# A change to a kernel

A Trainium2 kernel in raw Bass. Each change is traced through the code before it is run; then its result is given, and at the end why.

## The inputs

From the reference program:

~~~python
kernel_name = 'mk_gnn_preln_d1_gnn_r8_5a9f36'
_drawn_inputs = setup_inputs
def setup_inputs(seed: int=0):
    np.random.seed(seed)
    _w = jnp.asarray
    def _rec_inputs():
        import jax
        import jax.numpy as jnp
        _gk = jax.random.key(seed)
        x = -0.000202 + 1 * jax.random.normal(jax.random.fold_in(_gk, 1), (6250, 64), jnp.float32)
        src = jax.random.randint(jax.random.fold_in(_gk, 2), (200000,), 0, 6250, jnp.int32)
        dst = jax.random.randint(jax.random.fold_in(_gk, 3), (200000,), 0, 6250, jnp.int32)
        _o = jnp.argsort(dst, stable=True)
        src = src[_o]
        dst = dst[_o]
        return (x, src, dst)
    x, src, dst = _rec_inputs()
    def _L0_gnn_setup():
        import jax, jax.numpy as jnp
        import numpy as np
        N_NODES = 12500
        N_EDGES = 200000
        D = 64
        def _ngcf_conv(x, W1, W2, src, dst, n_nodes):
            ones = jnp.ones(src.shape[0], dtype=x.dtype)
            deg_out = jnp.clip(jax.ops.segment_sum(ones, src, num_segments=n_nodes), 1.0)
            deg_in = jnp.clip(jax.ops.segment_sum(ones, dst, num_segments=n_nodes), 1.0)
            norm = jax.lax.rsqrt(deg_out[src] * deg_in[dst])
            h_src = x[src]
            h_dst = x[dst]
            msg = (h_src @ W1 + h_src * h_dst @ W2) * norm[:, None]
            agg = jax.ops.segment_sum(msg, dst, num_segments=n_nodes)
            return x @ W1 + agg
        key = jax.random.key(seed)
        ks = jax.random.split(key, 8)
        s = 1.0 / np.sqrt(D)
        return {'x': jax.random.normal(ks[0], (N_NODES, D), dtype=jnp.float32), 'edge_src': jax.random.randint(ks[1], (N_EDGES,), 0, N_NODES, dtype=jnp.int32), 'edge_dst': jax.random.randint(ks[2], (N_EDGES,), 0, N_NODES, dtype=jnp.int32), 'W1_1': jax.random.normal(ks[3], (D, D), dtype=jnp.float32) * s, 'W2_1': jax.random.normal(ks[4], (D, D), dtype=jnp.float32) * s, 'W1_2': jax.random.normal(ks[5], (D, D), dtype=jnp.float32) * s, 'W2_2': jax.random.normal(ks[6], (D, D), dtype=jnp.float32) * s}
    _L0_gnn_all = _L0_gnn_setup()
    _L0_gnn_in = {k: v for k, v in _L0_gnn_all.items() if k in ('W1_1', 'W2_1', 'W1_2', 'W2_2')}
    del _L0_gnn_all
    return {'x': x, 'src': src, 'dst': dst, 'L0_gnn_W1_1': _L0_gnn_in['W1_1'], 'L0_gnn_W2_1': _L0_gnn_in['W2_1'], 'L0_gnn_W1_2': _L0_gnn_in['W1_2'], 'L0_gnn_W2_2': _L0_gnn_in['W2_2']}
def setup_inputs(seed=0):
    import zlib
    import numpy as np
    out = dict(_drawn_inputs(seed))
    spreads = {}
    factors = {}
    for name, (base, spread) in spreads.items():
        noise = np.random.default_rng([zlib.crc32(name.encode()), seed]).standard_normal(out[name].shape)
        drawn = base * np.exp(spread * noise) if base else spread * noise
        out[name] = jnp.asarray(drawn.astype(out[name].dtype))
    for name, factor in factors.items():
        out[name] = (out[name] * factor).astype(out[name].dtype)
    return out
~~~

## The kernel

This version passes the check below. Parts that the changes do not touch are left out, as marked.

~~~python
from contextlib import ExitStack
import concourse.bass as bass
from concourse import mybir
from concourse.alu_op_type import AluOpType as ALU
ACT = mybir.ActivationFunctionType
DT = mybir.dt
F32, I32, U32, I16, U16, U8 = DT.float32, DT.int32, DT.uint32, DT.int16, DT.uint16, DT.uint8
BF16, E4, E5, F32R = DT.bfloat16, DT.float8e4, DT.float8e5, DT.float32r
X_AXIS = mybir.AxisListType.X
N = 6250
E = 200000
D = 64
P = 128
NT = 49
# ... lines 15 to 19 left out
EPAIRS = HEAD * NHEAD + 2 * P
# ... lines 21 to 23 left out
EC = 1565
EDGE_CUTS = (0, 253, 581, 909, 1237, 1565)
NB = 13
BLOCK_TILES = [[0]] + [[2 * n - 1, 2 * n] for n in range(1, NB)]
# ... lines 28 to 36 stand in the diff
LAG = 10
# ... lines 38 to 43 stand in the diff
    return (hi & ~15) + 4 * (hi & 3) + ((hi >> 2) & 3)
class Line:
    def __init__(self, sem):
        self.sem, self.count, self.steps, self.seen = sem, 0, [], {}
        self.fast = None
    def after(self, *marks):
        for sem, value in marks:
            if self.seen.get(sem.name, 0) < value:
                self.seen[sem.name] = value
                self.steps.append(lambda e, s=sem, v=value: e.wait_ge(s, v))
    def do(self, fn):
        self.count += 1
        self.steps.append(lambda e: fn(e).then_inc(self.sem, 1))
        return (self.sem, self.count)
    def plain(self, fn):
        self.steps.append(fn)
    def dma(self, chan, fn):
        chan.count += 16
        self.steps.append(lambda e: fn(e).then_inc(chan.sem, 16))
        return (chan.sem, chan.count)
    def begin_general(self):
        self.fast, self.steps = self.steps, []
    def run(self, e, flag, flag_mark):
        for step in self.fast:
            step(e)
        e.wait_ge(*flag_mark)
        general = e.value_load(flag, min_val=0, max_val=1)
        with e.If(general):
            for step in self.steps:
                step(e)
# ... lines 74 to 76 left out
def ngcf_program(nc, x, srcp, headp, dstp, pairs, w11, w21, w12, w22, out):
    ctx = ExitStack()
    sb = lambda name, shape, dt: ctx.enter_context(nc.sbuf_tensor(name, shape, dt))
    sem = lambda name: ctx.enter_context(nc.semaphore(name))
# ... lines 81 to 100 stand in the diff
    rring = sb("rring", [P, 2, WIN], I16)
    krow = sb("krow", [P, 4, WIN], I16)
    scratch = sb("scratch", [P, 13312], U8)
# ... lines 104 to 107 left out
    identb = sb("identb", [P, P], BF16)
    identf = sb("identf", [P, P], F32)
    WA = [sb(f"WA_{i}", [P, D], F32) for i in range(2)]
    WB = [sb(f"WB_{i}", [P, D], F32) for i in range(2)]
    WQ = [sb(f"WQ_{i}", [P, 2 * D], F32) for i in range(2)]
    ones = sb("ones", [P, 1], BF16)
    g2 = sb("g2", [P, TILES], I32)
    nb1 = sb("nb1", [P, TILES], F32)
    rb = sb("rb", [P, TILES], F32)
    hbias = sb("hbias", [P, 2], F32)
    acch = sb("acch", [P, TILES], F32)
    blk = sb("blk", [P, TILES], I32)
    base = sb("base", [P, TILES], F32)
    acc2 = sb("acc2", [P, TILES], F32)
    off = sb("off", [P, TILES], I32)
    small = sb("small", [P, 11, NT], F32)
    chk = sb("chk", [P, 32], F32)
    onef = sb("onef", [P, 1], F32)
    flag = sb("flag", [1, 1], I32)
    def cut(t, start, nbytes, dt, p=P):
        return t[0:p, start:start + nbytes].bitcast(dt)
    def over(name, at, n):
# ... lines 130 to 159 stand in the diff
    eo = 4 * EC + 36 * EDGE_MAX
    hist = x1bytes[0:64, eo:eo + 640].bitcast(I32)
    digit = x1bytes[0:64, 4 * EC:4 * EC + 2560].bitcast(I32).rearrange("p (d c) -> p d c", d=4)
    pb = [ctx.enter_context(nc.psum_tensor(f"pb{i}", [P, 512], F32)) for i in range(3)]
    acc = [ctx.enter_context(nc.psum_tensor(f"acc{i}", [P, 512], F32)) for i in range(2)]
    pq = ctx.enter_context(nc.psum_tensor("pq", [P, 512], F32))
    pt = ctx.enter_context(nc.psum_tensor("pt", [P, 512], F32))
    pk = ctx.enter_context(nc.psum_tensor("pk", [P, 512], F32))
    sqjunk = yl[:, 0, 0:D].bitcast(F32)
    ch_h, ch_s0, ch_s1, ch_x, ch_w = (chan("d_" + n) for n in ("h", "s0", "s1", "x", "w"))
# ... lines 170 to 176 stand in the diff
                           (WQ[l], 0, 0, wa), (WQ[l], 1, 64, wa)):
            m_w = SP.dma(ch_w, lambda e, t=t, h=h, c=c, w=w: e.dma_start(t[halves[h], c:c + 64], w))
    PO.do(lambda e: e.iota(g2[:, 0:1], [[0, 1]], base=2 * P * (TILES - 1), channel_multiplier=2))
# ... lines 180 to 186 left out
        DVE.do(lambda e, t=t: e.memset(t[0:64, 64:128], 0.0))
# ... lines 188 to 196 left out
    DVE.do(lambda e: e.tensor_scalar(nb1[:, :], g2[:, :], -1.0, 0.5, op0=ALU.mult, op1=ALU.add))
# ... lines 198 to 200 left out
    def count_heads(lo, hi):
        AC.after(m_h, v_bias, v_hb)
        for s in range(lo, hi):
# ... lines 204 to 208 left out
        m = AC.do(lambda e: e.activation(blk[:, lo:hi], acch[:, lo:hi], ACT.Relu, bias=hbias[:, 0:1], scale=-0.5))
        for s in range(lo, hi):
            a_blk[s] = m
    def bases(lo, hi):
        DVE.after(a_blk[lo])
        m = DVE.do(lambda e: e.tensor_scalar(base[:, lo:hi], blk[:, lo:hi], float(HEAD), HEAD / 2.0, op0=ALU.mult, op1=ALU.add))
        for s in range(lo, hi):
# ... lines 216 to 221 left out
    def gather_block(s):
# ... lines 223 to 225 left out
        m_l2[s] = PO.dma(ch_l2[s % 2], lambda e: e.indirect_dma_start(
            l2ring[:, s % 2, :], None, dst_rows, bass.IndirectOffsetOnAxis(ap=blk[:, s:s + 1], axis=0)))
    def count_block(s):
# ... lines 229 to 232 left out
        a_off[s] = AC.do(lambda e: e.activation(off[:, s:s + 1], acc2[:, s:s + 1], ACT.Identity,
                                                bias=base[:, s:s + 1], scale=-0.5))
    def gather_edges(s):
# ... lines 236 to 238 left out
        m_el[s] = PO.dma(ch_el[s % 4], lambda e: e.indirect_dma_start(
            elring[:, s % 4, :, :].rearrange("p w c -> p (w c)"), None, pairs,
            bass.IndirectOffsetOnAxis(ap=off[:, s:s + 1], axis=0)))
    def rel(s):
# ... lines 243 to 245 left out
        a_rr[s] = AC.do(lambda e: e.activation(rring[:, s % 2, :], elring[:, s % 4, :, 1], ACT.Relu,
                                               bias=rb[:, s:s + 1], scale=-1.0))
    def key_rows(s):
# ... lines 249 to 251 left out
        v_krow[s] = DVE.do(lambda e: e.scalar_tensor_tensor(krow[:, s % 4, :], rring[:, s % 2, :], -8192.0,
                                                            elring[:, s % 4, :, 0], op0=ALU.mult, op1=ALU.add))
# ... lines 254 to 293 left out
    def in_clip(n):
        t0, t1 = BLOCK_NODES[n][0], BLOCK_NODES[n][-1] + 1
# ... lines 296 to 301 left out
    def in_scale_b(n):
        t0, t1 = BLOCK_NODES[n][0], BLOCK_NODES[n][-1] + 1
# ... lines 304 to 306 left out
    def edge_codes(i):
        a, b = EDGE_CUTS[i], EDGE_CUTS[i + 1]
        w = b - a
        s_, t0, t1, el, dg, fv, q, val = S[:, a:b], *(t[:, 0:w] for t in et[:7])
# ... lines 311 to 320 left out
        v3 = DVE.do(lambda e: e.scalar_tensor_tensor(el, t0, 1065353216.0, t1, op0=ALU.add, op1=ALU.add))
# ... lines 322 to 332 left out
        lo, hi = edge_words(i)
# ... lines 334 to 345 left out
    def edge_matmuls(i):
        w = EDGE_CUTS[i + 1] - EDGE_CUTS[i]
        lo, hi = edge_words(i)[0], ecode[i % 2][:, 16 * w:24 * w + 8]
# ... lines 349 to 351 left out
        for c in range(w):
            f = lambda e, c=c: e.matmul(pb[i % 2][0:64, 0:64], lo[:, c, :].bitcast(E5), hi[:, 8 * c:8 * c + 16].bitcast(E5),
# ... lines 354 to 356 left out
            else:
                PE.plain(f)
    def hist_copy(i):
        AC.after(t_hist[i])
        a_hist_bank[i % 2] = a_hist[i] = AC.do(lambda e: e.activation(hist[:, 32 * i:32 * i + 32], pb[i % 2][0:64, 0:32], ACT.Copy, scale=65536.0))
    dout, din, rout, rin, t_a, t_b, t_c, mean, var, rstd, rslot = (small[:, i, :] for i in range(11))
    a_root = [None]
    def root(src, mark, t0=0, t1=NT):
        AC.after(mark)
        if v_inv[0]:
            AC.after(v_inv[0])
        a_root[0] = AC.do(lambda e: e.activation(t_a[:, t0:t1], src[:, t0:t1], ACT.Sqrt))
    v_inv = [None]
    def inverse(src, dst, t0=0, t1=NT):
        a, b, c, s_, d = (t[:, t0:t1] for t in (t_a, t_b, t_c, src, dst))
# ... lines 372 to 378 left out
        m = DVE.do(lambda e: e.scalar_tensor_tensor(c, c, -0.5, s_, op0=ALU.mult, op1=ALU.mult))
        DVE.after(m)
        v_inv[0] = DVE.do(lambda e: e.scalar_tensor_tensor(d, c, 1.5, b, op0=ALU.add, op1=ALU.mult))
        return v_inv[0]
    def rsqrt(src, dst, mark):
        root(src, mark)
        return inverse(src, dst)
# ... lines 386 to 403 left out
    def norm_mean(loaded):
        DVE.after(loaded)
        m = DVE.do(lambda e: e.tensor_reduce(mean, xrv, axis=X_AXIS, op=ALU.add))
        DVE.after(m)
        return DVE.do(lambda e: e.tensor_single_scalar(mean, mean, -1.0 / D, op=ALU.mult))
    a_sq, a_h, t_ht = {}, {}, {}
    def norm_square(t, m):
# ... lines 411 to 413 left out
        a_sq[t] = AC.do(lambda e: e.activation(sqjunk, xrv[:, t, :], ACT.Square, bias=mean[:, t:t + 1],
                                               accum_out=var[:, t:t + 1]))
    def norm_scale_a():
        DVE.after(a_sq[NT - 1])
        root(var, DVE.do(lambda e: e.tensor_scalar(var, var, 1.0 / D, EPS, op0=ALU.mult, op1=ALU.add)))
    def norm_scale_b():
        DVE.after(inverse(var, rstd))
# ... lines 421 to 427 stand in the diff
    def block_cols(n):
        return slice(256 * (n - 1), 256 * n) if n else slice(24 * P, 25 * P)
    def h_transpose(n):
        tiles = BLOCK_NODES[n]
        firsts = [tiles[0], tiles[2]] if n else [NT - 2]
        q = len(a_xx0)
        bank = tbank[q % 3]
        PE.after(p_ident, a_h[tiles[-1]])
        if q >= 3:
            PE.after(a_xx0[list(a_xx0)[q - 3]])
        for i, q in enumerate(firsts):
            t_ht[n] = PE.do(lambda e, i=i, q=q: e.transpose(bank[:, P * i:P * i + P], hh[:, D * q:D * q + P], identf[:, :]))
        w = P * len(firsts)
        AC.after(t_ht[n])
        a_xx0[n] = AC.do(lambda e: e.activation(xx[:, block_cols(n)], bank[:, 0:w], ACT.Copy))
# ... lines 443 to 449 stand in the diff
        return DVE.do(lambda e: e.tensor_sub(o[:, :, 64:128], f, o[:, :, 0:64].bitcast(F32)))
    def bcast(v, tiles):
        return v[:, tiles[0]:tiles[0] + len(tiles)].unsqueeze(2).to_broadcast([P, len(tiles), D])
# ... lines 453 to 463 stand in the diff
        m = DVE.do(lambda e: e.tensor_copy(swapped(rslot, "p (m b a) -> p m a b"), swapped(rout, "p (m a b) -> p m a b")))
        DVE.after(m, a_h[NT - 1])
# ... lines 466 to 489 stand in the diff
    K32, P1, P2, EL, KK, EH, QQ = (prep[:, i, :] for i in range(7))
    def prepare(n):
        s0, w = BLOCK_TILES[n][0], sum(GROUPS[s] for s in BLOCK_TILES[n])
        c = lambda t: t[:, 0:w]
        ts = lambda o, in_, c0, c1, o0, o1: DVE.do(lambda e: e.tensor_scalar(c(o), c(in_), c0, c1, op0=o0, op1=o1))
        last = BLOCK_TILES[n - 1][-1] if n else None
        DVE.after(v_key[n], p_ident)
        if n:
            DVE.after(v_code[last])
# ... lines 499 to 512 left out
    def code_steps(s):
        n = 0 if s == 0 else (s + 1) // 2
        o = P * BLOCK_TILES[n].index(s)
        g = GROUPS[s]
        lo, hi = code_buffer(s)
        low_done = [None]
        def pick(y, which, e_):
            for k in range(4):
                m = DVE.do(lambda e, k=k: e.scalar_tensor_tensor(y[:, k, 0:g], which[:, o:o + g], float(k), e_[:, o:o + g].bitcast(F32),
                                                                 op0=ALU.is_equal, op1=ALU.mult))
            return m
        def low_words():
# ... lines 525 to 528 left out
            if s == 0:
                DVE.after(t_hist[3])
            elif s == 2:
# ... lines 532 to 537 stand in the diff
                low_done[0] = DVE.do(lambda e, j=j, op=op, k=k: e.tensor_scalar(
                    lo[:, 0:g, j:32:8].rearrange("p g k -> p k g"), yl[:, :, 0:g], k, 0x20202020, op0=op, op1=ALU.bitwise_and))
        def high_words():
            DVE.after(pick(yh, QQ, EH))
            for j in range(4):
                op, k = (ALU.logical_shift_left, 5 - 2 * j) if j <= 2 else (ALU.logical_shift_right, 1)
                nk = 4 if j == 0 else 3
                v_code[s] = DVE.do(lambda e, j=j, op=op, k=k, nk=nk: e.tensor_scalar(
                    hi[:, 0:g, j:j + 4 * nk - 3:4].rearrange("p g k -> p k g"), yh[:, 0:nk, 0:g], k, 0x60606060,
                    op0=op, op1=ALU.bitwise_and))
        return low_words, high_words
    def codes(s):
        for step in code_steps(s):
            step()
    bank_use = [0]
    bank_free = a_hist_bank
    t_applied, m_spill = {}, {}
    def a_block(n):
        return Asm if n == 0 else Abuf[n % 2]
    def build_banks(n):
        todo = []
        for i, s in enumerate(BLOCK_TILES[n]):
            for g0 in range(0, GROUPS[s], PER_BANK):
                todo.append((i, s, g0, min(PER_BANK, GROUPS[s] - g0)))
        return todo
    def build(n, item):
# ... lines 564 to 569 left out
        lo, hi = code_buffer(s)
        for g in range(ng):
            f = lambda e, g=g: e.matmul(pb[b][:, NT * g:NT * g + NT], lo[:, g0 + g, :].bitcast(E5),
                                        hi[:, g0 + g, :].bitcast(E5)[:, 0:NT], start=True, stop=True)
            if g == ng - 1:
                t_built[s] = PE.do(f)
            else:
                PE.plain(f)
        AC.after(t_built[s])
        if n >= 3:
            AC.after(t_applied[n - 2], m_spill[n - 2])
        o = a_block(n).bitcast(U16)[:, :, P * i + g0:P * i + g0 + ng].rearrange("p h g -> p g h")
        bank_free[b] = AC.do(lambda e: e.activation(o, pb[b][:, 0:NT * ng].rearrange("p (g h) -> p g h", h=NT),
                                                    ACT.Copy, scale=16384.0))
        a_built[n] = bank_free[b]
# ... lines 585 to 618 stand in the diff
            main(i + 1)
        def lows(a, b):
            for i in range(a, b - 1, 2):
                low(i, 0)
                low(i + 1, 1)
# ... lines 624 to 641 stand in the diff
    ch_r = [chan(f"d_r{i}") for i in range(2)]
    m_res = {}
    def lin_a(k, n, layer):
        bank, uv, w = acc[k % 2], UV[k % 2], P * len(BLOCK_NODES[n])
        up, down = slice(0, 64), slice(64, 128)
        parts = [(up, down, slice(0, 256)), (down, up, slice(256, 512))] if n else [(down, up, slice(0, P))]
        AC.after(t_applied[n + 100 * layer])
        if k >= 1:
            AC.after(v_s[k - 1])
        a_t[k] = AC.do(lambda e: e.activation(T[down, 0:w], bank[down, 0:w], ACT.Copy))
# ... lines 652 to 654 left out
        for s_, _, c in parts:
            v_s[k] = DVE.do(lambda e, s_=s_, c=c: e.tensor_add(uv[s_, c], bank[up, c], T[down, c]))
# ... lines 657 to 659 left out
    def lin_b(k, n, layer):
# ... lines 661 to 666 left out
        for i in range(len(BLOCK_NODES[n])):
            w = (WA if n and i < 2 else WB)[layer]
            PE.plain(lambda e, i=i, w=w: e.matmul(pq[:, 64 * i:64 * i + 64], UV[k % 2][:, P * i:P * i + P], w[:, :],
# ... lines 670 to 674 left out
        else:
            t_lin[k] = PE.do(lambda e: e.matmul(pq[:, 256:256 + D], xx[:, x0:x0 + P], WQ[layer][:, D:2 * D], start=True, stop=True))
    def lin_c(k, n, layer):
        tiles = BLOCK_NODES[n]
        nt = len(tiles)
        v3 = lambda t: t[:, 0:D * nt].rearrange("p (t d) -> p t d", d=D)
# ... lines 681 to 683 left out
        m = DVE.do(lambda e: e.scalar_tensor_tensor(v3(tmp), v3(pq[:, 0:256]), 1.0 if layer else 512.0, bcast(rin, tiles), op0=ALU.mult, op1=ALU.mult))
# ... lines 685 to 687 left out
        if n:
            halved = lambda t: t[:, 0:256].rearrange("p (h i d) -> p h i d", h=2, d=D)
            q = pq[:, 256:512].rearrange("p (i h d) -> p h i d", h=2, d=D)
            v_hp[k] = DVE.do(lambda e: e.tensor_add(halved(hp), halved(tmp), q))
        else:
            v_hp[k] = DVE.do(lambda e: e.tensor_add(hp[:, 0:D], tmp[:, 0:D], pq[:, 256:256 + D]))
        if layer:
            DVE.after(v_hp[k], m_res[k])
            if k - NB >= 2:
                DVE.after(m_out[k - 2])
            v_out[k] = DVE.do(lambda e: e.tensor_add(otile[:, k % 2, 0:D * nt], hp[:, 0:D * nt], xres[:, k % 2, 0:D * nt]))
            prev_split[0] = v_out[k]
            SP.after(v_out[k])
            t0 = tiles[0]
            m_out[k] = SP.dma(ch_o[k % 2], lambda e: e.dma_start(
                out[:, D * t0:D * (t0 + nt)], otile[:, k % 2, 0:D * nt]))
            return
        f = v3(xf)
        DVE.after(v_hp[k])
        m = DVE.do(lambda e: e.scalar_tensor_tensor(f, v3(hp), 0.0, bcast(rout, tiles), op0=ALU.max, op1=ALU.mult))
        mk = split_hidden(tiles, f, m)
        prev_split[0] = mk
        for t in tiles:
            v_x2[t] = mk
    def lin_relu(k, n):
# ... lines 713 to 715 left out
        if n:
            a_h1[k] = AC.do(lambda e: e.activation(h1p[:, :].rearrange("p (i h d) -> p h i d", h=2, d=D), hp[:, :].rearrange("p (h i d) -> p h i d", h=2, d=D), ACT.Relu))
        else:
            a_h1[k] = AC.do(lambda e: e.activation(h1p[:, 0:P].rearrange("p (b d) -> p b d", b=2),
                                                   hp[:, 0:D].unsqueeze(1).to_broadcast([P, 2, D]), ACT.Relu))
    def lin_d(k, n):
        tiles = BLOCK_NODES[n]
# ... lines 723 to 732 left out
        a_xx[n] = AC.do(lambda e: e.activation(xx[:, block_cols(n)], pt[:, 0:w], ACT.Copy))
    def load_residual(k, n):
        tiles = BLOCK_NODES[n]
        nt = len(tiles)
        if k == NB:
            SP.after(a_sign[TILES - 1])
        if k - NB >= 2:
            SP.after(v_out[k - 2])
        m_res[k] = SP.dma(ch_r[k % 2], lambda e: e.dma_start(
# ... lines 742 to 761 stand in the diff
    def widen(q):
        j, c = divmod(q, CHUNKS)
        if j == NB:
            return
# ... lines 766 to 772 stand in the diff
            ready += [t_built[TILES - 1]] + ([t_applied[L1_ORDER[-1]]] if q == 3 else [])
        DVE.after(*ready)
# ... lines 775 to 781 stand in the diff
        n, k = L2_ORDER[j], NB + j
        w = P * len(BLOCK_NODES[n])
        PE.after(v_wide[q], a_wide[q])
        if c == 0:
            PE.after(v_s[k - 2])
# ... lines 787 to 793 stand in the diff
            else:
                PE.plain(f)
        t_applied[n + 100] = t_chunk[q]
    flag_mark = []
    def check_graph():
        kall = room[:, 0:TILES * WIN].rearrange("p (s w) -> p s w", w=WIN)
        dn = room[:, 3264:3264 + 2 * (CHECK + 1)].bitcast(I32)
        scrap = elring[:, :, :, :].rearrange("p a b c -> p (a b c)").bitcast(U8)
        ch_c = chan("d_c")
        SP.after(t_built[TILES - 1], *[m_keep[s] for s in range(TILES - 4, TILES)])
        SP.dma(ch_c, lambda e: e.dma_start(kall.rearrange("p s w -> p (s w)"), keep))
        rows = bass.AP(dstp.tensor, 0, [[CHECK, P], [1, CHECK + 1]])
        m = SP.dma(ch_c, lambda e: e.dma_start(dn, rows))
# ... lines 807 to 835 left out
        flag_mark.append(DVE.do(lambda e: e.tensor_single_scalar(flag[:, :], chk[0:1, 5:6], 0.5, op=ALU.is_gt)))
# ... lines 837 to 851 left out
    sq_list = list(range(NT))
# ... lines 853 to 861 left out
    m_mean = norm_mean(m_x)
# ... lines 863 to 897 left out
    m_scale = norm_scale_b()
    for t in range(NT):
        norm_apply(t, m_scale)
# ... lines 901 to 933 left out
    codes(2)
    m_rout = inverse(dout, rout)
    split_input(m_rout)
# ... lines 937 to 943 stand in the diff
        if prev is not None:
            lin_a(prev[0], prev[1], 0)
        if n == NB - 1:
            checking = check_graph()
            next(checking)
        if 0 < n < NB - 2:
            in_scale_a(n + 2)
        banks = [] if n == NB - 1 else build_banks(n + 1) if n else build_banks(1)[13:]
        if 0 < n < NB - 1:
# ... lines 953 to 960 stand in the diff
                    if banks:
                        build(n + 1, banks.pop(0))
            if n == 1 and j in (2, 22):
# ... lines 964 to 966 left out
            if j == 4 and prev is not None:
                lin_b(prev[0], prev[1], 0)
                lin_c(prev[0], prev[1], 0)
            if j == 5 and 0 < n < NB - 1:
                high_words()
            if j == 6 and 0 < n < NB - 3:
                row(BLOCK_TILES[n + 3][0])
                row(BLOCK_TILES[n + 3][1])
            if j == 10 and n + 4 < NB:
                search(BLOCK_TILES[n + 4][0])
            if j == 8 and prev is not None:
                lin_relu(prev[0], prev[1])
            if j == 13 and prev is not None:
                lin_d(prev[0], prev[1])
            if j == 14 and n + 4 < NB:
                search(BLOCK_TILES[n + 4][1])
            if j == 16 and n + 2 < NB:
                prepare(n + 2)
                codes(BLOCK_TILES[n + 2][0])
                if 0 < n < NB - 2:
                    in_scale_b(n + 2)
            if j == 18 and n + 3 < NB:
                key_transpose(n + 3)
                key_store(n + 3)
            if n == NB - 1 and j == 5:
                load_residual(NB, L2_ORDER[0])
                load_residual(NB + 1, L2_ORDER[1])
                widen(0)
                widen(1)
                widen(2)
# ... lines 997 to 1002 stand in the diff
        k = NB + j
        layer = 1 if j else 0
        lin_a(prev[0], prev[1], layer)
        for c in range(CHUNKS):
            products(CHUNKS * j + c)
            if c == 2:
                lin_b(prev[0], prev[1], layer)
                lin_c(prev[0], prev[1], layer)
                if j and k + 1 < 2 * NB:
                    load_residual(k + 1, L2_ORDER[j + 1])
# ... lines 1013 to 1023 left out
    for c in ch_o + ch_sp + ch_keep:
        SP.after((c.sem, c.count))
    v_flag, = flag_mark
    lines = [PE, DVE, AC, PO, SP]
# ... lines 1028 to 1033 left out
    zo = lambda a, n, dt: cut(zone, a, n, dt)
    Tn = zo(0, 4 * EC, I32)
    field = zo(6272, 16 * EC, F32).rearrange("p (c k) -> p c k", k=4)
    hot = zo(31328, 2 * NB * 512, BF16)
    count = zo(44640, 2 * NB * 512, I16)
# ... lines 1039 to 1044 left out
    xt = x1bytes[:, 4 * EC:4 * EC + 4 * NT * D].bitcast(F32).rearrange("p (t d) -> p t d", d=D)
    sums = [pb[0], pb[1], pb[2], acc[0], acc[1], pt, pk]
    ch_f = chan("d_f")
    q_pe, q_dve, q_own, q_idx, q_row, q_got = (sem("q_" + n) for n in ("pe", "dve", "own", "idx", "row", "got"))
# ... lines 1049 to 1054 stand in the diff
        AC.after((AC.sem, AC.count))
        m = AC.do(lambda e: e.activation(dup, src.unsqueeze(2).to_broadcast([P, nt, 2, D]), ACT.Relu))
        PE.after(m)
        for i in range(nt):
            m = PE.do(lambda e, i=i: e.transpose(pq[:, P * i:P * i + P], T[:, P * i:P * i + P], identf[:, :]))
        AC.after(m)
        AC.do(lambda e: e.activation(gx[:, 512 * b:512 * b + P * nt], pq[:, 0:P * nt], ACT.Copy))
    def passed(e, s, value=1):
        e.wait_ge(s, value)
        e.sem_clear(s)
# ... lines 1065 to 1071 stand in the diff
    for t in range(NT):
        norm_square(t, m_mean)
# ... lines 1074 to 1084 stand in the diff
    for src, k in ((S, 0), (Tn, 2)):
        for half, (c0, op) in enumerate(((127, ALU.bitwise_and), (7, ALU.logical_shift_right))):
            DVE.after(mark, m_in)
            mark = DVE.do(lambda e, src=src, c0=c0, op=op: e.tensor_single_scalar(bits, src, c0, op=op))
            DVE.after(mark)
            mark = DVE.do(lambda e, k=k, half=half: e.tensor_copy(field[:, :, k + half], bits))
# ... lines 1091 to 1108 left out
    DVE.plain(degree_codes)
    PE.plain(degree_sums)
# ... lines 1111 to 1113 left out
    DVE.do(lambda e: e.tensor_single_scalar(dout, pb[0][:, 0:NT], 1.0, op=ALU.max))
    mark = DVE.do(lambda e: e.tensor_single_scalar(din, pb[1][:, 0:NT], 1.0, op=ALU.max))
    mark = rsqrt(dout, rout, mark)
# ... lines 1117 to 1123 stand in the diff
        line.after(m_table)
    all_wait()
    def rows_of(b):
        return slice(64 * (b // 7), 64 * (b // 7) + 64)
# ... lines 1128 to 1143 left out
    def edge_rows(e, src):
        with e.Fori(0, EC) as c:
            passed(e, q_idx)
            e.indirect_dma_start(row, None, src, bass.IndirectOffsetOnAxis(ap=curi, axis=0)).then_inc(q_row, 16)
# ... lines 1148 to 1151 left out
    def edge_sums(e):
        for b in range(NB):
            m = e.matmul(sums[b % 7][rows_of(b), :], zero[:, 0:64], zero, start=True, stop=False, skip_group_check=True)
        m.then_inc(q_pe, 1)
        with e.Fori(0, EC) as c:
            passed(e, q_dve)
            for part in range(3):
                for b in range(NB):
                    m = e.matmul(sums[b % 7][rows_of(b), :], parts[:, 64 * part:64 * part + 64], hot[:, 512 * b:512 * b + 512],
                                 start=False, stop=False, skip_group_check=True)
            m.then_inc(q_pe, 1)
    for layer in range(2):
        DVE.plain(edge_parts)
        PO.plain(lambda e, layer=layer: edge_rows(e, table[layer]))
        PE.plain(edge_sums)
        for b in range(NB):
# ... lines 1168 to 1171 left out
        for b in range(NB):
            tiles = list(range(4 * b, min(4 * b + 4, NT)))
            nt, w, c0, r = len(tiles), P * len(tiles), 512 * b, rows_of(b)
            w1, w2 = (WA[layer], WB[layer]) if b < 7 else (WB[layer], WA[layer])
            v3 = lambda t, nt=nt: t[:, 0:D * nt].rearrange("p (t d) -> p t d", d=D)
            if layer:
                m_res_ = loaded(v3(xres[:, 0, :]), x[:, D * tiles[0]:D * (tiles[0] + nt)].rearrange("p (t d) -> p t d", d=D))
            mark = AC.do(lambda e, b=b, r=r, w=w: e.activation(U[r, 0:w], sums[b % 7][r, 0:w], ACT.Copy))
            DVE.after(mark)
            mark = DVE.do(lambda e, r=r, w=w, c0=c0: e.tensor_mul(V[r, 0:w], U[r, 0:w], gx[r, c0:c0 + w]))
            PE.after(mark)
            for i, t in enumerate(tiles):
                c = slice(P * i, P * i + P)
                o, q = pq[:, 64 * i:64 * i + 64], pq[:, 256 + 64 * i:320 + 64 * i]
                PE.plain(lambda e, o=o, c=c, r=r, w1=w1, w2=w2: e.matmul(o, U[r, c], w1[r, :], start=True, stop=False))
                PE.plain(lambda e, o=o, c=c, r=r, w1=w1, w2=w2: e.matmul(o, V[r, c], w2[r, :], start=False, stop=True))
                mark = PE.do(lambda e, q=q, t=t, r=r, w1=w1, w2=w2: e.matmul(q, gx[r, P * t:P * t + P], w1[r, :], start=True, stop=True))
            DVE.after(mark)
            mark = DVE.do(lambda e, tiles=tiles, v3=v3: e.tensor_mul(v3(tmp), v3(pq[:, 0:256]), bcast(rin, tiles)))
            DVE.after(mark)
            mark = DVE.do(lambda e, nt=nt: e.tensor_add(hp[:, 0:D * nt], tmp[:, 0:D * nt], pq[:, 256:256 + D * nt]))
            DVE.after(mark)
            if layer:
                DVE.after(m_res_)
                mark = DVE.do(lambda e, nt=nt: e.tensor_add(otile[:, 0, 0:D * nt], hp[:, 0:D * nt], xres[:, 0, 0:D * nt]))
                SP.after(mark)
                mark = loaded(out[:, D * tiles[0]:D * (tiles[0] + nt)], otile[:, 0, 0:D * nt])
            else:
                mark = DVE.do(lambda e, tiles=tiles, v3=v3: e.scalar_tensor_tensor(
                    v3(xf), v3(hp), 0.0, bcast(rout, tiles), op0=ALU.max, op1=ALU.mult))
                SP.after(mark)
                mark = loaded(table[1][c0:c0 + w, :].rearrange("(t p) d -> p t d", p=P), v3(xf))
# ... lines 1204 to 1211 left out
_INS = ["x", "src", "dst", "L0_gnn_W1_1", "L0_gnn_W2_1", "L0_gnn_W1_2", "L0_gnn_W2_2"]
def kernel(**inputs):
# ... lines 1214 to 1216 left out
    x, src, dst, w11, w21, w12, w22 = (np.asarray(inputs[n]) for n in _INS)
# ... lines 1218 to 1221 left out
    pairs = np.zeros((EPAIRS, 2), src.dtype)
# ... lines 1223 to 1237 left out
~~~

## The check

Each version is built for the chip and then run in the instruction-level simulator with its race detector on. The run must end, and the outputs must be finite and agree with the reference within bounds. A version can fail by a data race, a semaphore race, a deadlock, NaN or inf, wrong values, a read of memory that it has not written, or a refusal by the build. The simulator fills memory that was never written with NaN and refuses most reads of bytes that still belong to an earlier tile.

## Change 1, to the kernel above

~~~diff
--- before.py
+++ after.py
@@ -28,9 +28,12 @@
 BLOCK_NODES = [[NT - 1]] + [list(range(4 * (n - 1), 4 * n)) for n in range(1, NB)]
 TILE_ID = [TILES - 1] + list(range(TILES - 1))
 GROUPS = [P // 2] + [P] * (TILES - 1)
-HI_ORDER = list(range(42, NT)) + list(range(42))
+NARROW = [*range(32), NT - 1]
+WIDE = range(32, 48)
 CHUNK = 7
-GROUP = 8
+PLAN = "MMMMLP" "MMPMMLP" "MMPMMLP" "MPMMPMPE"
+FIRST_PLAN = "MMMML" * 3 + "MMMM" + "P" * 8 + "E"
+WIDE_BY_DVE = (1, 2, 5)
 L1_ORDER = list(range(NB))
 L2_ORDER = [11, 12] + list(range(1, 11)) + [0]
 PER_BANK = 10
@@ -38,6 +41,8 @@
 CHECK = 1563
 def slot(t):
     return t if t == NT - 1 else (t & ~3) + 2 * (t & 1) + ((t >> 1) & 1)
+def x2_slot(t):
+    return 0 if t == NT - 1 else t + 1
 def column(hi):
     if hi == NT - 1:
         return hi
@@ -81,20 +86,21 @@
     chan = lambda name: Chan(sem(name))
     spill = nc.dram_tensor("spill", [NB - 3, P, NT * 512], U8).ap()
     keep = nc.dram_tensor("keep", [P, TILES * WIN], I16).ap()
+    spill0 = nc.dram_tensor("spill0", [P, NT * P], U8).ap()
     table = [nc.dram_tensor(f"table{i}", [NPAD, D], F32).ap() for i in range(2)]
     PE, DVE, AC, PO, SP = (Line(sem("s_" + n)) for n in ("pe", "dve", "act", "pool", "sp"))
     headb = sb("headb", [P, NHEAD], I32)
     hjunk = sb("hjunk", [P, NHEAD], U8)
     xx = sb("xx", [P, 25 * P], F32)
     X1_at = nc.sbuf_base
-    X1 = sb("X1", [P, NT * 192], BF16)
+    X1 = sb("X1", [P, len(NARROW) * 384 + len(WIDE) * 512], U8)
     zone_at = nc.sbuf_base
-    zone = sb("zone", [P, 2 * NT * 512 + NT * 384 + NT * 256], U8)
-    Asmall = sb("Asmall", [P, NT * P], U8)
+    zone = sb("zone", [P, 2 * NT * 512 + NT * 512], U8)
     code_at = nc.sbuf_base
     code = sb("code", [P, 46080], U8)
     K16 = sb("K16", [P, 4, 2 * P], I16)
-    xr = sb("xr", [P, NT * D], F32)
+    pool_at = nc.sbuf_base
+    pool = sb("pool", [P, 9216 + 3 * 4096], U8)
     l2ring = sb("l2ring", [P, 2, HEAD], I32)
     elring = sb("elring", [P, 4, WIN, 2], I32)
     h1p = sb("h1p", [P, 256], F32)
@@ -130,30 +136,33 @@
         return nc.alloc_sbuf_tensor_at(name, [P, n], F32R, offset=at)[:, :]
     ABYTES = NT * 512
     Abuf = [cut(zone, i * ABYTES, ABYTES, U8).rearrange("p (h w) -> p h w", h=NT) for i in range(2)]
-    Asm = Asmall[:, :].rearrange("p (h w) -> p h w", h=NT)
-    X1v = X1[:, :].rearrange("p (t c) -> p t c", t=NT)
-    X2 = over("X2", zone_at + 2 * ABYTES + NT * 128, NT * P).rearrange("p (t c) -> p t c", t=NT)
-    hh = cut(zone, 2 * ABYTES + NT * 384, NT * 256, F32)
+    xr = cut(pool, 0, 4 * NT * D, F32)
+    Asm = cut(pool, 4 * NT * D, NT * P, U8).rearrange("p (h w) -> p h w", h=NT)
+    X1v = cut(X1, 0, len(NARROW) * 384, BF16).rearrange("p (t c) -> p t c", c=192)
+    X1f = over("X1f", X1_at + len(NARROW) * 384, len(WIDE) * P).rearrange("p (t c) -> p t c", c=P)
+    X2 = over("X2", zone_at + 2 * ABYTES, NT * P).rearrange("p (t c) -> p t c", t=NT)
+    hh = cut(code, 23040, 4 * NT * D, F32)
+    wide0 = over("wide0", code_at + 23040 + 4 * NT * D, len(WIDE) * P).rearrange("p (t w) -> p t w", w=P)
+    wide1 = [over(f"wide1_{i}", pool_at + 9216 + 4096 * i, 1024).rearrange("p (t w) -> p t w", w=512) for i in range(3)]
     CODE_AT = {0: (zone, 2 * ABYTES), 2: (zone, 0)}
     def code_buffer(s):
         t, o = CODE_AT.get(s, (code, 23040 * ((s - 1) % 2)))
         return (cut(t, o, 16384 if s else 8192, U32).rearrange("p (g j) -> p g j", j=32),
                 cut(t, o + (16384 if s else 8192), 6656 if s else 3328, U32).rearrange("p (g j) -> p g j", j=13))
     hv = hh.rearrange("p (t d) -> p t d", d=D)
-    x1bytes = X1[:, :].bitcast(U8)
+    x1bytes = X1[:, :]
     S = x1bytes[:, 0:4 * EC].bitcast(I32)
     EDGE_MAX = max(b - a for a, b in zip(EDGE_CUTS, EDGE_CUTS[1:]))
     et = [x1bytes[:, 4 * EC + 4 * EDGE_MAX * i:4 * EC + 4 * EDGE_MAX * (i + 1)].bitcast(I32) for i in range(7)]
     etpair = x1bytes[:, 4 * EC + 28 * EDGE_MAX:4 * EC + 36 * EDGE_MAX].bitcast(U32)
     ecode = [cut(zone, i * 32768, 96 * EDGE_MAX + 32, U32) for i in range(2)]
-    xrb = xr[:, :].bitcast(U8)
+    xrb = pool
     UV = [xrb[:, 2048 * i:2048 * (i + 1)].bitcast(F32) for i in range(2)]
     T = xrb[:, 4096:6144].bitcast(F32)
-    hp = xrb[:, 8192:9216].bitcast(F32)
-    tmp = xrb[:, 9216:10240].bitcast(F32)
-    xf = xrb[:, 10240:11264].bitcast(F32)
-    xd = xrb[:, 11264:12288].bitcast(F32)
-    xrv = xr[:, :].rearrange("p (t d) -> p t d", d=D)
+    hp = xrb[:, 6144:7168].bitcast(F32)
+    tmp = xrb[:, 7168:8192].bitcast(F32)
+    xf = xrb[:, 8192:9216].bitcast(F32)
+    xrv = xr.rearrange("p (t d) -> p t d", d=D)
     l2f = l2ring[:, :, :].rearrange("p r w -> p (r w)").bitcast(F32)
     otile = l2f[:, 0:512].rearrange("p (r w) -> p r w", r=2)
     xres = l2f[:, 512:1024].rearrange("p (r w) -> p r w", r=2)
@@ -170,7 +179,7 @@
     m_s0 = SP.dma(ch_s0, lambda e: e.dma_start(S[:, 0:EDGE_CUTS[1]], srcp[:, 0:EDGE_CUTS[1]]))
     m_h = AC.dma(ch_h, lambda e: e.dma_start(headb[:, :], headp.partition_broadcast(P)))
     m_s1 = SP.dma(ch_s1, lambda e: e.dma_start(S[:, EDGE_CUTS[1]:EC], srcp[:, EDGE_CUTS[1]:EC]))
-    m_x = AC.dma(ch_x, lambda e: e.dma_start(xr[:, :], x))
+    m_x = AC.dma(ch_x, lambda e: e.dma_start(xr, x))
     halves = slice(0, 64), slice(64, 128)
     for l, (wa, wb) in enumerate(((w11, w21), (w12, w22))):
         for t, h, c, w in ((WA[l], 0, 0, wa), (WA[l], 1, 0, wb), (WB[l], 0, 0, wb), (WB[l], 1, 0, wa),
@@ -421,7 +430,7 @@
         return DVE.do(lambda e: e.tensor_mul(mean, mean, rstd))
     def norm_apply(t, m, to=None):
         AC.after(m)
-        a_h[t] = AC.do(lambda e: e.activation(hv[:, slot(t) if to is None else to, :], xrv[:, t, :], ACT.Relu,
+        a_h[t] = AC.do(lambda e: e.activation(hv[:, slot(t), :] if to is None else to[:, t, :], xrv[:, t, :], ACT.Relu,
                                               bias=mean[:, t:t + 1], scale=rstd[:, t:t + 1]))
     tbank = [pt, acc[0], acc[1]]
     a_xx0 = {}
@@ -443,7 +452,7 @@
     v_x1, v_x2 = {}, {}
     def split_hidden(tiles, f, mark):
         n = len(tiles)
-        o = X2[:, tiles[0]:tiles[0] + n, :]
+        o = X2[:, x2_slot(tiles[0]):x2_slot(tiles[0]) + n, :]
         DVE.after(mark)
         m = DVE.do(lambda e: e.tensor_copy(o[:, :, 0:64], f))
         DVE.after(m)
@@ -453,11 +462,14 @@
     prev_split = [None]
     a_hi, a_mid, v_rest, v_f = {}, {}, {}, {}
     def split_input(m_rout):
-        order = HI_ORDER
-        chunks = [order[i:i + CHUNK] for i in range(0, NT, CHUNK)]
-        view = lambda o: xrb[:, o:o + 4 * D * CHUNK].bitcast(F32).rearrange("p (t d) -> p t d", d=D)
-        F, R = ([view(4 * D * CHUNK * (2 * b + i)) for i in range(2)] for b in range(2))
-        part = lambda k, i: X1v[:, chunks[k][0]:chunks[k][0] + CHUNK, 64 * i:64 * i + 64]
+        chunks = [range(a, a + 8) for a in range(0, 48, 8)] + [range(NT - 1, NT)]
+        view = lambda o, n: xrb[:, o:o + 256 * n].bitcast(F32).rearrange("p (t d) -> p t d", d=D)
+        F, R = ([lambda n, o=2048 * (2 * b + i): view(o, n) for i in range(2)] for b in range(2))
+        is_wide = lambda k: chunks[k][0] in WIDE
+        def part(k, i):
+            tiles = chunks[k]
+            a = WIDE.index(tiles[0]) if is_wide(k) else NARROW.index(tiles[0])
+            return (X1f if is_wide(k) else X1v)[:, a:a + len(tiles), 64 * i:64 * i + 64]
         swapped = lambda t, o: t[:, 0:48].rearrange(o, a=2, b=2)
         DVE.after(m_rout)
         DVE.do(lambda e: e.tensor_copy(rslot[:, 48:49], rout[:, 48:49]))
@@ -466,24 +478,30 @@
         last = len(chunks)
         for k in range(last + 2):
             if k < last:
+                tiles = chunks[k]
+                n, t0 = len(tiles), tiles[0]
                 if k >= 2:
                     DVE.after(v_rest[k - 2])
-                t0 = chunks[k][0]
-                v_f[k] = DVE.do(lambda e, k=k, t0=t0: e.tensor_mul(F[k % 2], hv[:, t0:t0 + CHUNK, :], bcast(rslot, chunks[k])))
+                v_f[k] = DVE.do(lambda e, k=k, n=n, t0=t0: e.tensor_mul(F[k % 2](n), hv[:, t0:t0 + n, :], bcast(rslot, chunks[k])))
                 AC.after(v_f[k])
-                a_hi[k] = AC.do(lambda e, k=k: e.activation(part(k, 0), F[k % 2], ACT.Copy))
+                a_hi[k] = AC.do(lambda e, k=k, n=n: e.activation(part(k, 0), F[k % 2](n), ACT.Copy))
             if 0 <= k - 1 < last:
-                q = k - 1
+                q, n = k - 1, len(chunks[k - 1])
                 DVE.after(a_hi[q])
-                if q >= 2:
-                    DVE.after(v_x1[chunks[q - 2][0]])
-                v_rest[q] = DVE.do(lambda e, q=q: e.tensor_sub(R[q % 2], F[q % 2], part(q, 0)))
-                AC.after(v_rest[q])
-                a_mid[q] = AC.do(lambda e, q=q: e.activation(part(q, 1), R[q % 2], ACT.Copy))
-            if 0 <= k - 2 < last:
-                q = k - 2
+                if is_wide(q):
+                    v_rest[q] = DVE.do(lambda e, q=q, n=n: e.tensor_sub(part(q, 1), F[q % 2](n), part(q, 0).bitcast(F32)))
+                    for t in chunks[q]:
+                        v_x1[t] = v_rest[q]
+                else:
+                    if q >= 2 and not is_wide(q - 2):
+                        DVE.after(v_x1[chunks[q - 2][0]])
+                    v_rest[q] = DVE.do(lambda e, q=q, n=n: e.tensor_sub(R[q % 2](n), F[q % 2](n), part(q, 0)))
+                    AC.after(v_rest[q])
+                    a_mid[q] = AC.do(lambda e, q=q, n=n: e.activation(part(q, 1), R[q % 2](n), ACT.Copy))
+            if 0 <= k - 2 < last and not is_wide(k - 2):
+                q, n = k - 2, len(chunks[k - 2])
                 DVE.after(a_mid[q])
-                m = DVE.do(lambda e, q=q: e.tensor_sub(part(q, 2), R[q % 2], part(q, 1)))
+                m = DVE.do(lambda e, q=q, n=n: e.tensor_sub(part(q, 2), R[q % 2](n), part(q, 1)))
                 for t in chunks[q]:
                     v_x1[t] = m
     v_prep, v_code, t_built, a_built = {}, {}, {}, {}
@@ -532,6 +550,8 @@
                 DVE.after(t_hist[4])
             elif s >= 3:
                 DVE.after(t_built[s - 2])
+                if s == 4:
+                    DVE.after(t_applied[0])
             DVE.after(m)
             for j in range(8):
                 op, k = (ALU.logical_shift_left, 5 - j) if j <= 5 else (ALU.logical_shift_right, j - 5)
@@ -585,34 +605,49 @@
     ch_sp = [chan(f"d_sp{i}") for i in range(2)]
     def spill_block(n):
         SP.after(a_built[n])
-        m_spill[n] = SP.dma(ch_sp[n % 2], lambda e: e.dma_start(spill[n - 1], Abuf[n % 2].rearrange("p h w -> p (h w)")))
+        m_spill[n] = SP.dma(ch_sp[n % 2], lambda e: e.dma_start(spill[n - 1] if n else spill0,
+                                                                a_block(n).rearrange("p h w -> p (h w)")))
     seq = [0]
+    t_pair, v_pair, a_wide0 = {}, {}, []
+    HI_AT = {column(hi): hi for hi in range(NT)}
+    HI_OF = {slot(hi): hi for hi in range(NT)}
     a_t, v_s = {}, {}
+    def widen_pair(n, p):
+        g = 8 * (n - 1) + p
+        o, A = wide1[g % 3], a_block(n)[:, 32 + 2 * p:34 + 2 * p, :]
+        ready = [a_built[n], t_pair[g - 3] if g >= 3 else t_applied[0], m_spill[0]]
+        if p in WIDE_BY_DVE:
+            DVE.after(*ready)
+            v_pair[g] = DVE.do(lambda e: e.tensor_scalar(o, A, 1.0 / 512, None, op0=ALU.mult))
+        else:
+            AC.after(*ready)
+            v_pair[g] = AC.do(lambda e: e.activation(o, A, ACT.Copy, scale=1.0 / 512))
+    def widen_first():
+        AC.after(a_built[0])
+        a_wide0.append(AC.do(lambda e: e.activation(wide0, Asm[:, 32:48, :], ACT.Copy, scale=1.0 / 512)))
     def apply_steps(n):
         k = seq[0]
         seq[0] += 1
-        order = HI_ORDER
         bank = acc[k % 2]
         w = P * len(BLOCK_NODES[n])
         A8 = a_block(n).bitcast(E4)
-        cols = {slot(hi): column(hi) for hi in range(NT)}
+        last = len(NARROW) - 1
         def main(i):
-            hi = order[i]
+            t = NARROW[i]
             if i == 0:
                 PE.after(a_built[n])
                 if k >= 2:
                     PE.after(v_s[k - 2])
                 else:
                     PE.after(*a_xx0.values())
-            PE.after(v_x1[hi])
-            f = lambda e: e.matmul(bank[:, 0:w], X1v[:, hi, 0:128], A8[:, cols[hi], 0:w], start=(i == 0), stop=(i == NT - 1))
-            if i == NT - 1:
+            PE.after(v_x1[t])
+            f = lambda e: e.matmul(bank[:, 0:w], X1v[:, i, 0:128], A8[:, column(HI_OF[t]), 0:w], start=(i == 0), stop=(i == last))
+            if i == last:
                 t_applied[n] = PE.do(f)
             else:
                 PE.plain(f)
         def low(i, half, a=0, b=w):
-            hi = order[i]
-            PE.plain(lambda e: e.matmul(bank[64 * half:64 * half + 64, a:b], X1v[:, hi, 128:192], A8[:, cols[hi], a:b],
+            PE.plain(lambda e: e.matmul(bank[64 * half:64 * half + 64, a:b], X1v[:, i, 128:192], A8[:, column(HI_OF[NARROW[i]]), a:b],
                                         start=False, stop=False, skip_group_check=True))
         def mains(i):
             main(i)
@@ -624,18 +659,32 @@
             if (b - a) % 2:
                 low(b - 1, 0, 0, w // 2)
                 low(b - 1, 1, w // 2, w)
-        steps = []
-        for a in range(0, NT - 1, GROUP):
-            b = min(a + GROUP, NT - 1)
-            steps += [(lambda i=i: mains(i), True) for i in range(a, b, 2)]
-            if b == NT - 1:
-                def end(a=a, b=b):
-                    PE.after(v_x1[order[NT - 1]])
-                    lows(a, NT)
-                    main(NT - 1)
-                steps.append((end, True))
+        def pair(p):
+            g = 8 * (n - 1) + p
+            PE.after(v_pair[g] if n else a_wide0[0])
+            for i in range(2):
+                t = slot(HI_AT[32 + 2 * p + i])
+                moving = wide1[g % 3][:, i, :] if n else wide0[:, 2 * p + i, :]
+                PE.after(v_x1[t])
+                t_pair[g] = PE.do(lambda e, t=t, moving=moving: e.matmul(bank[:, 0:w], X1f[:, t - 32, :], moving,
+                                                                         start=False, stop=False))
+        def end(a):
+            PE.after(v_x1[NARROW[last]])
+            lows(a, last + 1)
+            main(last)
+        steps, done, low_done, pairs = [], 0, 0, 0
+        for kind in FIRST_PLAN if n == 0 else PLAN:
+            if kind == "M":
+                steps.append((lambda i=done: mains(i), True, None))
+                done += 2
+            elif kind == "L":
+                steps.append((lambda a=low_done, b=done: lows(a, b), False, None))
+                low_done = done
+            elif kind == "P":
+                steps.append((lambda p=pairs: pair(p), True, pairs))
+                pairs += 1
             else:
-                steps.append((lambda a=a, b=b: lows(a, b), False))
+                steps.append((lambda a=low_done: end(a), True, None))
         return k, steps
     v_v, t_lin, v_hp, a_h1, a_xx, t_h1t, v_out, m_out = {}, {}, {}, {}, {}, {}, {}, {}
     ch_o = [chan(f"d_o{i}") for i in range(2)]
@@ -742,20 +791,22 @@
             xres[:, k % 2, 0:D * nt], x[:, D * tiles[0]:D * (tiles[0] + nt)]))
     RING, CHUNKS, BY_DVE = 4, NT // CHUNK, 4
     wide = [over(f"wide{i}", at, 512 * CHUNK) for i, at in enumerate([code_at + 2048 * CHUNK * i for i in range(3)] + [X1_at])]
-    HI_AT = {column(hi): hi for hi in range(NT)}
     HALVES = ((0, 4), (4, CHUNKS))
     ch_ld = [[chan(f"d_ld{i}{h}") for h in range(2)] for i in range(2)]
     v_wide, a_wide, t_chunk, m_load = {}, {}, {}, {}
     def counts_at(j):
-        n = L2_ORDER[j]
-        return Asm if n == 0 else Abuf[(j + 1) % 2]
+        if L2_ORDER[j]:
+            return Abuf[(j + 1) % 2]
+        return cut(zone, ABYTES * ((j + 1) % 2), NT * P, U8).rearrange("p (h w) -> p h w", h=NT)
     def load_half(j, h):
         n = L2_ORDER[j]
+        w = P * len(BLOCK_NODES[n])
+        src = spill[n - 1] if n else spill0
         a, b = (CHUNK * c for c in HALVES[h])
         q = CHUNKS * (j - 2) + HALVES[h][1] - 1
         SP.after(m_spill[n], v_wide[q], a_wide[q])
         m_load[j, h] = SP.dma(ch_ld[j % 2][h], lambda e: e.dma_start(counts_at(j)[:, a:b, :].rearrange("p h w -> p (h w)"),
-                                                                    spill[n - 1][:, 512 * a:512 * b]))
+                                                                    src[:, w * a:w * b]))
     def wide_at(q):
         w = P * len(BLOCK_NODES[L2_ORDER[q // CHUNKS]])
         return wide[q % RING][:, 0:CHUNK * w].rearrange("p (t w) -> p t w", w=w)
@@ -766,7 +817,7 @@
         o, n = wide_at(q), L2_ORDER[j]
         A = counts_at(j)[:, CHUNK * c:CHUNK * (c + 1), :]
         h = int(c >= HALVES[0][1])
-        ready = [m_load[j, h]] if 2 <= j < NB - 1 else [a_built[n]]
+        ready = [m_load[j, h]] if j >= 2 else [a_built[n]]
         if q >= RING:
             ready.append(t_chunk[q - RING])
         else:
@@ -775,7 +826,7 @@
         v_wide[q] = DVE.do(lambda e: e.tensor_copy(o[:, 0:BY_DVE, :], A[:, 0:BY_DVE, :]))
         AC.after(*ready)
         a_wide[q] = AC.do(lambda e: e.activation(o[:, BY_DVE:CHUNK, :], A[:, BY_DVE:CHUNK, :], ACT.Copy))
-        if c == HALVES[h][1] - 1 and j + 2 < NB - 1:
+        if c == HALVES[h][1] - 1 and j + 2 < NB:
             load_half(j + 2, h)
     def products(q):
         j, c = divmod(q, CHUNKS)
@@ -787,7 +838,7 @@
         for i in range(CHUNK):
             hi = HI_AT[CHUNK * c + i]
             PE.after(v_x2[hi])
-            f = lambda e, i=i, hi=hi: e.matmul(acc[k % 2][:, 0:w], X2[:, hi, :], wide_at(q)[:, i, :],
+            f = lambda e, i=i, hi=hi: e.matmul(acc[k % 2][:, 0:w], X2[:, x2_slot(hi), :], wide_at(q)[:, i, :],
                                                start=(c == 0 and i == 0), stop=(c == CHUNKS - 1 and i == CHUNK - 1))
             if i == CHUNK - 1:
                 t_chunk[q] = PE.do(f)
@@ -937,7 +988,7 @@
     prev = None
     for n in L1_ORDER:
         k, steps = apply_steps(n)
-        if 1 <= n <= NB - 3:
+        if n <= NB - 3:
             spill_block(n)
         if 0 < n < NB - 2:
             in_degrees(n + 2)
@@ -953,8 +1004,12 @@
             low_words, high_words = code_steps(BLOCK_TILES[n + 1][1])
             low_words()
         opened = 0
-        for j, (step, open_) in enumerate(steps):
+        if n == 0:
+            widen_first()
+        for j, (step, open_, used) in enumerate(steps):
             step()
+            if n and used is not None and used + 3 < 8:
+                widen_pair(n, used + 3)
             if open_:
                 opened += 1
                 for _ in range(2 if opened in (9, 14, 19, 21) else 1):
@@ -997,6 +1052,9 @@
                 for _ in range(4):
                     next(checking)
         assert not banks
+        if n < NB - 1:
+            for p in range(3):
+                widen_pair(n + 1, p)
         prev = (k, n)
     widen(3)
     for j, n in enumerate(L2_ORDER):
@@ -1049,6 +1107,7 @@
     def loaded(dst, src):
         return SP.dma(ch_f, lambda e: e.dma_start(dst, src))
     gx = cut(code, 0, 4 * NPAD, F32)
+    hg = cut(zone, 62720, 4 * NT * D, F32).rearrange("p (t d) -> p t d", d=D)
     U, V = UV
     def transposed(b, src, nt):
         dup = T[:, 0:P * nt].rearrange("p (t b d) -> p t b d", b=2, d=D)
@@ -1065,7 +1124,7 @@
     all_wait()
     loaded(S, srcp)
     loaded(Tn, dstp[0:P * EC].rearrange("(p c) -> p c", p=P))
-    m_in = loaded(xr[:, :], x)
+    m_in = loaded(xr, x)
     p_count = PO.do(lambda e: e.iota(count, [[1, NB * 512]], base=0, channel_multiplier=0))
     v_zero = DVE.do(lambda e: e.memset(zero, 0.0))
     m_mean = norm_mean(m_in)
@@ -1074,11 +1133,11 @@
     norm_scale_a()
     m_scale = norm_scale_b()
     for t in range(NT):
-        norm_apply(t, m_scale, t)
+        norm_apply(t, m_scale, hg)
     all_wait()
     for q in range(13):
         tiles = range(4 * q, min(4 * q + 4, NT))
-        transposed(q, hv[:, tiles[0]:tiles[-1] + 1, :], len(tiles))
+        transposed(q, hg[:, tiles[0]:tiles[-1] + 1, :], len(tiles))
     all_wait()
     bits = hot[:, 0:2 * EC].bitcast(I32)
     mark = v_zero
@@ -1117,7 +1176,7 @@
     DVE.after(mark)
     mark = rsqrt(din, rin, mark)
     DVE.after(mark)
-    mark = DVE.do(lambda e: e.tensor_mul(xt, hv, bcast(rout, range(NT))))
+    mark = DVE.do(lambda e: e.tensor_mul(xt, hg, bcast(rout, range(NT))))
     SP.after(mark)
     m_table = loaded(table[0].rearrange("(t p) d -> p t d", p=P), xt)
     for line in lines:
~~~

### Trace

1. Hunks in order.
 - Constants: NARROW (33 tiles: 0..31 and 48), WIDE (32..47), PLAN, FIRST_PLAN and WIDE_BY_DVE replace HI_ORDER and GROUP. `x2_slot` is new.
 - Buffers: DRAM `spill0` is new. X1 is resized, zone shrinks, Asmall is dropped, and `pool` replaces xr. `hh` moves into code, Asm into pool, X2 to zone+50176. X1f, `wide0` and three `wide1` slots are new. hp, tmp and xf move, and xd goes.
 - `norm_apply` takes a view. `split_hidden` and `products` use `x2_slot`.
 - `split_input` uses 8-tile chunks with a wide branch. Code tile 4 gains a wait.
 - `spill_block` handles block 0. `widen_pair`, `widen_first` and `pair` are new, and steps become triples.
 - Second layer: block 0 is reloaded from `spill0`. General path: `hg` lies in zone.

2. Sizes.
 - X1 = 33*384 + 16*512 = 12672 + 8192 = 20864, and X1f starts at 12672. The edge tenants end at 6260 + 11808 + 640 = 18708, and general `xt` ends at 18804. Both fit.
 - zone = 75264. X2 is 50176 + 49*512 = 75264, exact.
 - code: hh is 23040..35584 and wide0 is 35584..43776, under 46080.
 - pool: xr is 0..12544, Asm 12544..18816, wide1 9216..21504, exact.
 - Net SBUF change: +2048 - 6272 - 6272 + 8960 = -1536. Space is no concern.

3. Does code tile 4 overwrite hh or wide0? Odd tiles use code 0..23040, tile 2 uses zone 0, and tile 4 is the first at 23040. Its low words come from `code_steps(BLOCK_TILES[n + 1][1])` at n=1, after all of apply(0) is emitted, so `t_applied[0]` exists. That mark follows wide0's readers, and `main` waits `v_x1`, which follows the reads of hh by `v_f`. The h transposes are earlier on PE, where matmuls finish in order. `DVE.after(t_applied[0])` closes it.

4. `split_input`. Chunks 0..6 are six of eight tiles and then [48]; chunks 4 and 5 are wide. F is at 0 and 2048, R at 4096 and 6144, and 8*256 = 2048 fits. The lambdas bind o, n, k and t0.
 - k=0: F[0] is multiplied, then copied to part(0,0) by ACT.
 - q=4: `v_rest` writes part(4,1) into X1f after `a_hi[4]`, and `v_x1` for 32..39 is that mark.
 - q=6: the wait on `v_x1` of q-2 is skipped because chunk 4 is wide. R[0] was last read for chunk 2 by the DVE subtraction emitted at k=4. At k=6 the code runs `DVE.after(v_rest[4])`, a later count on the same semaphore, so that read is complete. ACT's read ended with `a_mid[2]`, which DVE waited on.
 - k=8 finishes chunk 6 after `a_mid[6]`. Every tile gets a `v_x1`.

5. Is the early X1 data still live when X1f is written? The first write to X1 is `a_hi[0]`, behind `v_f`, behind `m_rout`, and the old tensor covered the same edge bytes. F lands on xr only after `DVE.after(m, a_h[NT - 1])`.

6. Plans. FIRST_PLAN has 16 M, 3 L, 8 P, 1 E = 28 steps. PLAN has M 4+4+4+4 = 16, P 1+2+2+3 = 8, 3 L and E, also 28. Open steps number 25. The passing code had 24 mains plus the end, also 25, so the build pacing and `assert not banks` hold. Lows cover 0..8, 8..16 and 16..24; the end covers 24..33 with i=32 (tile 48) split by halves. `start` is at i=0 and `stop` at i=32, which is last. Every j test printed (at most 22) is still reached.

7. Are values and indexes right? Bytes hold counts; as E4, c below 16 reads as c/512, and `scale=1.0 / 512` and `1.0 / 512` give the same for wide tiles. `column` permutes within 32..47, and `HI_AT[32 + 2p + i]` followed by `slot` gives t in 32..47, indexing X1f by t-32, in the slot order of hv. Narrow tiles use `column(HI_OF[t])`, the old mapping. Both wide operands are F32R, as in the second layer, and output widths 128 and 512 stay within one bank.

8. `widen_pair` ring. n=1: g=0,1,2 wait `t_applied[0]`; g=3 waits t_pair[0], just emitted. n=2, p=0: g=8 waits t_pair[5]. Last: n=12, p=7: g=95 waits t_pair[92]. Slot g%3 is reused after its reader. Block 0 stores keys -8..-1, never looked up. Each wait names an earlier emitted mark, so no cycle forms. Prefetch for n+1 runs after all its banks are built.

9. Does wide1 overwrite Asm while it is read? PE and `widen_first` reads precede `t_applied[0]` (PE waits `a_wide0[0]`), and the spill DMA is covered by `m_spill[0]` in `ready`. xr's tail is dead by then. xf ends at 9216, where wide1 begins.

10. Channel sharing: spills 0 and 2 use ch_sp[0], yet `build` waits on spills only for n>=3. Can increments mix? ACT runs `widen_pair(1, 0)`, which waits `m_spill[0]`, before any build(2), and spill 2 waits `a_built[2]`. So spill 0 has fully landed before spill 2 starts. Abuf readers, now ACT and DVE too, finish before `t_applied`, on which the rebuild waits.

11. Second layer. j=12 lies at ABYTES*(13%2), the slot of j=10. Half 0 is bytes 0..3584, half 1 3584..6272, both in j=10's first half. The loads wait chunks 73 and 76, both past it. Source slices are 128*a:128*b, and `m_load[12, h]` is set at j=10. X2 slot 0 overlaps code tile 0 bytes, dead since `a_built[0]`. Ring slot 3 at X1_at reaches into X1f but waits the last `t_applied`.

12. General path: hg is 62720..75264; the printed tenants end at 57952. Other cuts there are left out. gx covers code 0..25088, and hg no longer meets it.

13. Names. `over("wide0", code_at + ...)` and the later `over(f"wide{i}", ...)` with i=0 both pass "wide0" to `alloc_sbuf_tensor_at`, with different offsets and shapes. Would the builder refuse or merge them? The Trainium skill does not say, and no printed line decides. `wide1_0` and `wide1` differ. Left-out lines might still name xd, which cannot be judged.

14. Weighing: no data or semaphore race, cycle or wrong index was found. The riskiest access is the widened pair written over Asm, closed by `t_applied[0], m_spill[0]` in `ready`. The repeated tensor name is the remaining risk and would show first, at build. The forecast is a pass, with that reserve.

Verdict before the run: it passes the check (chance of passing: 69 in 100).

### Result

The version passed the check.

## Why change 1 passed

A near version failed with a data race:

~~~text
RaceCondition: Single-core race (core 0)
WRITE(pool) without proper synchronization with prior op READ(wide1_0_52) which is PE instruction #2072, but this WRITE is only synchronized with PE instructions through #2071.
Prior Instruction I-7361 :  PE Matmult out=[dt.float32@acc1_set:[[512, 128], [1, 512]]] in=[dt.float32r@wide1_0_52_set:[[1024, 128], [1, 512]], dt.float32r@X1f_49_set:[[2048, 128], [1, 128]]] start_tensor_calc=False stop_tensor_calc=False tile_size=(128, 128) tile_position=(0, 0)  update:S[s_pe]++1
[cut]
~~~

From that version to this one:

~~~diff
--- before.py
+++ after.py
@@ -160,8 +160,7 @@
     UV = [xrb[:, 2048 * i:2048 * (i + 1)].bitcast(F32) for i in range(2)]
     T = xrb[:, 4096:6144].bitcast(F32)
-    hp = xrb[:, 8192:9216].bitcast(F32)
-    tmp = xrb[:, 9216:10240].bitcast(F32)
-    xf = xrb[:, 10240:11264].bitcast(F32)
-    xd = xrb[:, 11264:12288].bitcast(F32)
+    hp = xrb[:, 6144:7168].bitcast(F32)
+    tmp = xrb[:, 7168:8192].bitcast(F32)
+    xf = xrb[:, 8192:9216].bitcast(F32)
     xrv = xr.rearrange("p (t d) -> p t d", d=D)
     l2f = l2ring[:, :, :].rearrange("p r w -> p (r w)").bitcast(F32)
~~~

The passing version stays correct because, on the fast path, pool bytes from 9216 on hold only the three `wide1` slots once `t_applied[0]` and `m_spill[0]` have passed. The easiest break was the small work buffers sharing `pool`. Now `xf = xrb[:, 8192:9216]` ends exactly where `wide1[0]` begins, and `hp` and `tmp` lie below it.

In the near version `tmp` was 9216..10240 and `xf` 10240..11264, both inside `wide1[0]`, which spans 9216..13312. `lin_c` writes them on DVE for the previous block while the pair matmuls of the current block read that slot.

The message fits block 1. At step 4 `lin_b` and `lin_c` for block 0 are emitted, and the next PLAN entry is `P`. The write knows PE only through #2071, likely `t_lin[0]`. Read #2072 of `wide1_0` into `acc1` is then likely the first matmul of `pair(0)`. No printed line orders that read with the write. The message does not name the writing instruction, but `tmp` and `xf` both overlap that matmul's 9216..11264.

The rule comes from the message: accesses to the same bytes on two engines, at least one of them a write, need a semaphore order. Here the code removes the overlap instead.

On a chip. No chip run of this version is shown, and a pass in the simulator leaves that open.

The trace in hindsight. The forecast was right. Step 9 decided it with "xf ends at 9216, where wide1 begins", together with the exact pool layout in step 2. It named the boundary without following the `lin_c` writes against the pair reads. Step 13 left open whether two allocations both named "wide0" would be refused; the pass settles that the build accepts them. The same step's doubt about a leftover use of `xd` is settled too. Step 12 rested partly on left-out zone cuts, and it concerns the general path, which runs only under `e.If(general)`; nothing shown says that this run took it, so the pass does not settle that step.

To carry over. When new buffers are carved from a region that also holds fixed-offset scratch views, list every view's byte range and lifetime, and compare scratch writes for the previous block with reads of the new buffer in the current one.
